# A change to a kernel

A Trainium2 kernel in raw Bass. Each change is traced through the code before it is run; then its result is given, and at the end why.

## The inputs

From the reference program:

~~~python
kernel_name = 'mk_xattn_ffn_d1_seqx_r2_4c7ecb'
~~~

The reference program's inputs, by name, type and shape:

~~~text
x: float32 [16, 512, 512]
ctx_1024: float32 [16, 77, 512]
L0_xattn_w_sim: float32 [1536]
L0_xattn_b_sim: float32 [1]
L0_xattn_W_qv: float32 [2048, 512]
L0_xattn_b_qv: float32 [512]
L0_ffn_W1: float32 [512, 2048]
L0_ffn_b1: float32 [2048]
L0_ffn_quantum_phases: float32 [2048]
L0_ffn_quantum_weights_real: float32 [2048]
L0_ffn_quantum_weights_imag: float32 [2048]
L0_ffn_W2: float32 [2048, 512]
L0_ffn_b2: float32 [512]
~~~

## The kernel

This version passes the check below. Parts that the changes do not touch are left out, as marked.

~~~python
from contextlib import ExitStack
import numpy as np
import concourse.bass as bass
from concourse import mybir
ALU = mybir.AluOpType
ACT = mybir.ActivationFunctionType
AX = mybir.AxisListType
F32 = mybir.dt.float32
F32R = mybir.dt.float32r
P = 128
TWO_PI = 2 * np.pi
TURN = 1 / TWO_PI
# ... lines 13 to 19 left out
def xattn_ffn(nc, x, ctx_rows, w_sim, b_sim, W_qv, b_qv, W1, b1, theta, w_real, w_imag, W2, b2, out):
    B, R, D = x.shape
    J = ctx_rows.shape[1]
    F = W1.shape[1]
    C = D // P
    RT = R // P
    FT = F // P
    CR = 112
# ... lines 28 to 34 stand in the diff
    out_rows = out.rearrange("b (t p) d -> b p t d", p=P)
    ctx_flat = ctx_rows.rearrange("b j d -> (b j) d")
    w1_dram = W1.rearrange("(c p) f -> p c f", p=P)
    w2_dram = W2.rearrange("(f p) d -> f p d", p=P)
    wqv_dram = W_qv.rearrange("(q c p) d -> q p c d", q=4, p=P)
    w2_split = nc.dram_tensor("w2_split", [FT, P, 2 * D], F32).ap()
    wq_split = nc.dram_tensor("wq_split", [C, P, 2 * D], F32).ap()
    hq_split = nc.dram_tensor("hq_split", [B * J, 2 * D], F32).ap()
    hqw_split = nc.dram_tensor("hqw_split", [B * J, 2 * D], F32).ap()
    g_split = nc.dram_tensor("g_split", [P, 2 * C, B * J], F32).ap()
    v_dram = nc.dram_tensor("v_dram", [B * J, 1], F32).ap()
    with ExitStack() as ctx:
        def sb(name, shape, dt=F32):
            return ctx.enter_context(nc.sbuf_tensor(name, shape, dt))
        def psum(name, shape):
            return ctx.enter_context(nc.psum_tensor(name, shape, F32))
        def sem(name):
            return ctx.enter_context(nc.semaphore(name))
        acc = psum("acc", [P, RT, D])
        hid = psum("hid", [P, 2, R])
        mis = psum("mis", [P, 2, 512])
        w1_sb = sb("w1_sb", [P, C, F])
        w1s = sb("w1s", [P, 2, 2, C, P], F32R)
        w2s = sb("w2s", [P, 4, 2, D], F32R)
# ... lines 59 to 61 left out
        T = sb("T", [P, 2, 2, C, R], F32R)
        X = sb("X", [P, 2, RT, D])
        xin = sb("xin", [P, 2, D])
        h2 = sb("h2", [P, 2, R])
        ph = sb("ph", [P, 2, R])
        kk = sb("kk", [P, R])
# ... lines 68 to 79 stand in the diff
        hqs = sb("hqs", [P, 2, D], F32R)
# ... lines 81 to 87 stand in the diff
        kth = sb("kth", [P, FT])
        arg = sb("arg", [P, 2, FT])
        trig = sb("trig", [P, 2, FT])
# ... lines 91 to 97 stand in the diff
        mscale = sb("mscale", [P, RT, 3])
        quarter = sb("quarter", [P, RT])
# ... lines 100 to 110 left out
        hb = sb("hb", [P, C])
        s_const = sem("s_const"); s_w1 = sem("s_w1"); s_w03 = sem("s_w03"); s_ident0 = sem("s_ident0")
# ... lines 113 to 124 stand in the diff
        act_hi = sem("act_hi"); act_lo = sem("act_lo"); ffn2_done = sem("ffn2_done")
        a_evac = sem("a_evac"); b_evac = sem("b_evac"); out_stored = sem("out_stored")
        ctx_in = sem("ctx_in"); xin_in = [sem(f"xin_in{i}") for i in range(2)]; x_in = sem("x_in")
        wq_in = [sem(f"wq_in{i}") for i in range(2)]
        st1 = sem("st1"); mo1 = sem("mo1"); rs1 = sem("rs1"); xn1 = sem("xn1"); tr1 = sem("tr1")
        t1_hi = sem("t1_hi"); t1_lo = sem("t1_lo"); sim_done = sem("sim_done"); simt_done = sem("simt_done")
        simr_done = sem("simr_done"); rmax_done = sem("rmax_done"); shift_done = sem("shift_done")
        exp_done = sem("exp_done"); rsum_done = sem("rsum_done"); rrec_done = sem("rrec_done")
        prob_done = sem("prob_done"); mbc_done = sem("mbc_done"); gmax_done = sem("gmax_done")
        ebc_done = sem("ebc_done"); erec_done = sem("erec_done"); at_done = sem("at_done")
        at_hi = sem("at_hi"); at_lo = sem("at_lo"); hqh_done = sem("hqh_done"); full_done = sem("full_done")
        hbr_done = sem("hbr_done"); hb_done = sem("hb_done")
        w0t_done = sem("w0t_done"); w0_hi = sem("w0_hi"); w0_lo = sem("w0_lo")
        prt_done = sem("prt_done"); pr_hi = sem("pr_hi"); pr_lo = sem("pr_lo")
        chunk_done = sem("chunk_done"); att_done = sem("att_done")
# ... lines 140 to 142 left out
        def need(eng, s, count):
            if isinstance(count, int) and count <= 0:
                return
            eng.wait_ge(s, count)
        def settle(eng):
            eng.wait_ge(s_ident, 1)
        def batches(eng, attention_first, body, rest):
            attention_first()
            body(0, 0, True, False)
            with eng.Fori(0, (B - 2) // 2) as i:
                body(2 * i + 1, 1, False, False)
# ... lines 154 to 159 stand in the diff
            col = lambda v: v.rearrange("(t p) -> t p", p=P)
            at = lambda k, n: tmp_w[k:k + n, 0:P]
            row = lambda v, n: v.rearrange("(a d) -> a d", a=1).to_broadcast([n, D])
            sp.dma_start(X[:, 1], wqv_dram[1]).then_inc(s_w1q_raw, 16)
            consts = [(at(0, FT), col(theta)), (at(FT, FT), col(w_real)), (at(2 * FT, FT), col(w_imag)),
                      (at(3 * FT, FT), col(b1)), (at(4 * FT, C), col(w_sim[0:D])),
                      (at(4 * FT + C, C), col(w_sim[2 * D:3 * D])),
                      (bsim[:], b_sim.rearrange("(a d) -> a d", a=1).to_broadcast([P, 1])),
# ... lines 168 to 210 stand in the diff
                sp.dma_start(w2s[:, f % 4].bitcast(F32).rearrange("p a d -> p (a d)"), w2_split[f]
                             ).then_inc(w2_in[f % 4], 16)
            def ctx_load(n):
# ... lines 214 to 220 stand in the diff
                             ).then_inc(ctx_in, 16)
            def xin_load(n, t):
                if t < 2:
                    need(sp, tr2, RT * n - 2 + t + 1)
                else:
                    sp.wait_ge(tr1, RT * n + t - 1)
                sp.dma_start(xin[:, t % 2], x_rows[bass.ds(n, 1), :, t].rearrange("b p d -> (b p) d")
                             ).then_inc(xin_in[t % 2], 16)
# ... lines 229 to 232 left out
            def wq_load(n, c):
                if c < 2:
                    need(sp, att_done, RT * n)
                else:
                    sp.wait_ge(chunk_done, (C - 1) * n + c - 1)
                sp.dma_start(wqs[:, c % 2].bitcast(F32).rearrange("p a d -> p (a d)"), wq_split[c]
                             ).then_inc(wq_in[c % 2], 16)
            def store(b, par):
                sp.wait_ge(b_evac, RT * (b + 1))
# ... lines 242 to 267 stand in the diff
                    if f == 5:
                        x_load(n, pn)
                    if f == NA - 2:
                        wq_load(n, 0)
                        wq_load(n, 1)
                    if f == NA:
# ... lines 274 to 280 left out
        def _(pe):
            def three(dst, w_hi, w_lo, m_hi, m_lo, start, stop, done=None):
                pe.matmul(dst, w_hi, m_hi, start=start, stop=False)
                pe.matmul(dst, w_hi, m_lo, start=False, stop=False)
                mm = pe.matmul(dst, w_lo, m_hi, start=False, stop=stop)
                if done is not None:
                    mm.then_inc(done, 1)
            pe.wait_ge(s_ident, 1)
# ... lines 289 to 309 stand in the diff
                need(pe, h2_done, g - 1)
                if f == 0:
                    pe.wait_ge(t2_lo, RT * (b + 1))
                w = w1s[:, f % 2]
                for c in range(C):
                    three(hid[:, f % 2], w[:, 0, c], w[:, 1, c], T[:, par, 0, c], T[:, par, 1, c],
# ... lines 316 to 330 left out
            def transpose_rows(n, t, ready, done, left):
                pe.wait_ge(ready, RT * n + t + 1)
                need(pe, *left)
                for c in range(C):
                    tr = pe.transpose(mis[:, t % 2, c * P:(c + 1) * P], xin[:, t % 2, c * P:(c + 1) * P], ident[:])
# ... lines 336 to 346 left out
            def sim_rows(n):
                pe.wait_ge(simt_done, n + 1)
                for t in range(RT):
                    tr = pe.transpose(mis[:, 1, t * J:(t + 1) * J], simt[:, t * P:(t + 1) * P], ident[0:J, 0:J])
                tr.then_inc(simr_done, 1)
            def spread_max(n):
                pe.wait_ge(rmax_done, n + 1)
                for t in range(RT):
                    tr = pe.transpose(mis[:, 0, t * P:(t + 1) * P], rmax[:, t:t + 1].to_broadcast([P, P]), ident[:])
                tr.then_inc(mbc_done, 1)
            def prob_turn(n):
                pe.wait_ge(prob_done, n + 1)
                for t in range(RT):
                    tr = pe.transpose(mis[0:J, 1, t * P:(t + 1) * P], prob[:, t], ident[:])
                tr.then_inc(at_done, 1)
            def hq_hat(n, c):
# ... lines 363 to 367 left out
                hq = hqs[0:J, :, c * P:(c + 1) * P]
# ... lines 369 to 408 left out
            def body(b, par, first, last):
                n, pn = b + 1, 1 - par
                for f in range(FT):
                    hidden(b, f, par)
                    if not last:
# ... lines 414 to 418 left out
                            tr_first(n, 3)
                        if f == 4:
# ... lines 421 to 447 stand in the diff
            batches(pe, attention_first, body, rest)
        @block.scalar
        def _(sc):
            for c in range(C):
                if c == 0:
                    sc.wait_ge(s_w1q_raw, 16)
# ... lines 454 to 474 stand in the diff
                nc.scalar.copy(w1s[:, f % 2, 0], w1_sb[:, :, f * P:(f + 1) * P]).then_inc(w1_hi, 1)
            def phase_and_hidden(b, f):
                g = FT * b + f
                sc.wait_ge(hid_done, g + 1)
                need(sc, q_done, g - 1)
                nc.scalar.activation(ph[:, f % 2], hid[:, f % 2], ACT.Identity, bias=hbias[:, f:f + 1],
                                     scale=HSCALE).then_inc(t_done, 1)
                need(sc, act_lo, g - 1)
                nc.scalar.activation(h2[:, f % 2], hid[:, f % 2], ACT.Identity, bias=b1c[:, f:f + 1],
                                     scale=1.0).then_inc(h2_done, 1)
            def relu_high(g, f):
                sc.wait_ge(q_done, g + 1)
                need(sc, ffn2_done, g - 3)
                nc.scalar.activation(act[:, f % 4, 0], h2[:, f % 2], ACT.Relu).then_inc(act_hi, 1)
            def sine(b, f):
                sc.wait_ge(r_done, FT * b + f + 1)
                nc.scalar.activation(ph[:, f % 2], ph[:, f % 2], ACT.Sin, scale=TWO_PI_BELOW).then_inc(s_done, 1)
            def turned_high(n, t, par, ready, done):
                sc.wait_ge(ready, RT * n + t + 1)
                nc.scalar.copy(T[:, par, 0, :, t * P:(t + 1) * P],
# ... lines 495 to 501 stand in the diff
                nc.scalar.activation(prob[:], prob[:], ACT.Exp).then_inc(exp_done, 1)
                sc.wait_ge(gmax_done, n + 1)
                nc.scalar.activation(e_bc[:], mis[:, 0], ACT.Exp, bias=gmax[:], scale=1.0, accum_out=esum[:]
                                     ).then_inc(ebc_done, 1)
            def prob_high(n):
                sc.wait_ge(at_done, n + 1)
                nc.scalar.copy(at_s[:, 0], mis[0:J, 1]).then_inc(at_hi, 1)
            def w0_high(n, c):
                sc.wait_ge(w0t_done, C * n + c + 1)
# ... lines 511 to 523 stand in the diff
                for t in range(RT):
                    turned_high(0, t, 0, tr2, t2_hi)
                sc.wait_ge(s_w1, 16)
                w1_high(0, 0, True)
                w1_high(1, 1, True)
            def body(b, par, first, last):
                n, pn = b + 1, 1 - par
                for f in range(FT):
# ... lines 532 to 543 left out
                    if f == 3:
                        turned_high(n, 2, pn, tr1, t1_hi)
                        turned_high(n, 3, pn, tr1, t1_hi)
                    if f == 4:
                        sim_bias(n)
                    if f == 6:
# ... lines 550 to 566 stand in the diff
                relu_high(FT * B - 1, FT - 1)
            batches(sc, attention_first, body, rest)
        @block.vector
        def _(ve):
# ... lines 571 to 575 left out
            def low(dst, value, high):
                return ve.tensor_tensor(dst, value, high.bitcast(F32), ALU.subtract)
# ... lines 578 to 593 left out
            link(ve.tensor_tensor(camp[:], trig[:, 1], wre[:], ALU.mult))
            link(ve.tensor_tensor(kth[:], trig[:, 0], wim[:], ALU.mult))
            link(ve.tensor_tensor(camp[:], camp[:], kth[:], ALU.add))
            link(ve.scalar_tensor_tensor(out=camp[:], in0=camp[:], scalar=0.1, in1=wim[:],
                                         op0=ALU.mult, op1=ALU.mult))
# ... lines 599 to 622 stand in the diff
                ve.scalar_tensor_tensor(out=h2[:, f % 2], in0=ph[:, f % 2], scalar=camp[:, f:f + 1],
                                        in1=h2[:, f % 2], op0=ALU.mult, op1=ALU.add).then_inc(q_done, 1)
            def reduce_phase(b, f):
                g = FT * b + f
                ve.wait_ge(t_done, g + 1)
                need(ve, r_done, g)
                ve.tensor_scalar(kk[:], ph[:, f % 2], ROUND, -ROUND, ALU.add, ALU.add).then_inc(k_done, 1)
                ve.wait_ge(k_done, g + 1)
                ve.tensor_tensor(ph[:, f % 2], ph[:, f % 2], kk[:], ALU.subtract).then_inc(r_done, 1)
# ... lines 632 to 636 left out
            def stats_first(n, t):
                ve.wait_ge(xin_in[t % 2], 16 * (RT // 2 * n + t // 2 + 1))
                ve.bn_stats(st[:, t], xin[:, t % 2]).then_inc(st1, 1)
            def norm_first(n, t):
                ve.wait_ge(rs1, RT // 2 * n + t // 2 + 1)
                ve.tensor_scalar(xin[:, t % 2], xin[:, t % 2], mv[:, t, 1:2], rstd[:, t:t + 1],
                                 ALU.subtract, ALU.mult).then_inc(xn1, 1)
# ... lines 644 to 654 left out
            def probabilities(n):
# ... lines 656 to 662 left out
                ve.tensor_tensor(prob[:], prob[:], rrec[:].unsqueeze(2).to_broadcast([P, RT, J]), ALU.mult
# ... lines 664 to 666 left out
            def prob_low(n):
                ve.wait_ge(at_hi, n + 1)
# ... lines 669 to 677 stand in the diff
                ve.wait_ge(erec_done, n + 1)
                ve.tensor_scalar(hb[:], hb_raw[:], erec[:], None, ALU.mult).then_inc(hb_done, 1)
            def w0_chunk(n, c):
                if c == 0:
                    ve.wait_ge(hb_done, n + 1)
                need(ve, w0_lo, C * n + c)
                ve.scalar_tensor_tensor(out=tmp_w[:], in0=w3_sb[:, c], scalar=hb[:, c:c + 1], in1=w0_sb[:, c],
                                        op0=ALU.mult, op1=ALU.add).then_inc(w0t_done, 1)
            def w0_low(n, c):
                ve.wait_ge(w0_hi, C * n + c + 1)
# ... lines 688 to 704 stand in the diff
                w0_chunk(n, c)
                pr_chunk(n, c)
                w0_low(n, c)
                pr_low_(n, c)
            def evacuate(par, t, done):
                ve.tensor_tensor(X[:, par, t], X[:, par, t], acc[:, t], ALU.add).then_inc(done, 1)
# ... lines 711 to 715 left out
            def stats_second(n, par):
                for t in range(RT):
                    ve.wait_ge(x2_done, RT * n + t + 1)
                    ve.bn_stats(st[:, t], X[:, par, t]).then_inc(st2, 1)
            def norm_second(n, par, t):
                ve.wait_ge(rs2, n + 1)
                if t >= 2:
                    ve.wait_ge(tr2, RT * n + t - 1)
                ve.tensor_scalar(xin[:, t % 2], X[:, par, t], mv[:, t, 1:2], rstd[:, t:t + 1],
                                 ALU.subtract, ALU.mult).then_inc(xn2, 1)
# ... lines 726 to 730 left out
            def add_last_part(b, par, whole):
                ve.wait_ge(ffn2_done, FT * (b + 1))
                if whole:
                    ve.wait_ge(xb2_done, b + 1)
                else:
                    ve.wait_ge(a_evac, RT * (b + 1))
                for t in range(RT):
                    evacuate(par, t, b_evac)
# ... lines 739 to 759 left out
            def body(b, par, first, last):
                n, pn = b + 1, 1 - par
                for f in range(FT):
# ... lines 763 to 789 stand in the diff
                    if f == 5:
                        row_max(n)
                    if f == 6:
# ... lines 793 to 816 stand in the diff
                g = FT * B - 1
                sine_term(g, FT - 1)
                relu_low(g, FT - 1)
                add_last_part(B - 1, (B - 1) % 2, True)
            batches(ve, attention_first, body, rest)
        @block.gpsimd
        def _(po):
            po.memset(ident[:], 0.0).then_inc(s_ident0, 1)
            po.memset(mhalf[:], -0.5).then_inc(s_mhalf, 1)
            po.memset(eps_t[:], EPS).then_inc(s_mhalf, 1)
            po.memset(quarter[:], 0.25).then_inc(s_mhalf, 1)
            po.memset(mscale[:, :, 0:2], 0.5).then_inc(s_mhalf, 1)
            po.memset(mscale[:, :, 2:3], 1.0 / D).then_inc(s_mhalf, 1)
# ... lines 830 to 838 stand in the diff
                po.wait_ge(w1_hi, g + 1)
                po.tensor_tensor(w1s[:, f % 2, 1], w1_sb[:, :, f * P:(f + 1) * P], w1s[:, f % 2, 0].bitcast(F32),
                                 ALU.subtract).then_inc(w1_lo, 1)
            def moments(t0, t1, stats_done, stats_count, step, count, done):
                po.wait_ge(stats_done, stats_count)
                halves = st[:, t0:t1].rearrange("p t (h k) -> p t h k", h=2)
                po.tensor_tensor(mv[:, t0:t1], halves[:, :, 0], halves[:, :, 1], ALU.add).then_inc(step, 1)
                po.tensor_tensor(dev[:, t0:t1], halves[:, :, 0, 1], halves[:, :, 1, 1], ALU.subtract).then_inc(step, 1)
                po.wait_ge(step, count - 3)
# ... lines 848 to 850 left out
                po.tensor_tensor(dev[:, t0:t1], dev[:, t0:t1], quarter[:, t0:t1], ALU.mult).then_inc(step, 1)
                po.wait_ge(step, count)
                po.tensor_tensor(vareps[:, t0:t1], mv[:, t0:t1, 2], dev[:, t0:t1], ALU.add).then_inc(step, 1)
                po.wait_ge(step, count + 1)
                po.tensor_tensor(vareps[:, t0:t1], vareps[:, t0:t1], eps_t[:, t0:t1], ALU.add).then_inc(step, 1)
                po.wait_ge(step, count + 2)
                po.tensor_tensor(rstd[:, t0:t1], vareps[:, t0:t1], mhalf[:, t0:t1], ALU.pow).then_inc(done, 1)
            def deviation_first(n, half):
# ... lines 859 to 873 stand in the diff
                po.tensor_tensor(X[:, par], X[:, par], bqv_bc[:].unsqueeze(1).to_broadcast([P, RT, D]), ALU.add
                                 ).then_inc(xb_done, 1)
            def add_b2(n, par):
                po.wait_ge(xn2, RT * (n + 1))
                po.tensor_tensor(X[:, par], X[:, par], b2_bc[:].unsqueeze(1).to_broadcast([P, RT, D]), ALU.add
                                 ).then_inc(xb2_done, 1)
            def attention_first():
# ... lines 881 to 890 stand in the diff
                w1_low(0, 0)
                w1_low(1, 1)
            def body(b, par, first, last):
# ... lines 894 to 918 stand in the diff
                        add_b2(n, pn)
            batches(po, attention_first, body, lambda: None)
# ... lines 921 to 938 left out
~~~

## The check

Each version is built for the chip and then run in the instruction-level simulator with its race detector on. The run must end, and the outputs must be finite and agree with the reference within bounds. A version can fail by a data race, a semaphore race, a deadlock, NaN or inf, wrong values, a read of memory that it has not written, or a refusal by the build. The simulator fills memory that was never written with NaN and refuses most reads of bytes that still belong to an earlier tile.

## Change 1, to the kernel above

~~~diff
--- before.py
+++ after.py
@@ -28,7 +28,7 @@
     CN = B * J // CR
     NV = 4 * FT + 2 * C
     LAG = 3
-    NA = 9
+    NA = 10
     HSCALE = float(0.1 * TURN)
     assert R == 512 and D == 512 and CN * CR == B * J and FT % 4 == 0 and B % 2 == 0
     x_rows = x.rearrange("b (t p) d -> b p t d", p=P)
@@ -68,12 +68,11 @@
         act = sb("act", [P, 4, 2, R], F32R)
         prs = sb("prs", [P, 2, 2, R], F32R)
         w0s = sb("w0s", [P, 2, 2, D], F32R)
-        full = sb("full", [P, R])
+        full = sb("full", [P, C, R])
         tmp_w = sb("tmp_w", [P, D])
-        tmp_p = sb("tmp_p", [P, R])
         bqv_bc = sb("bqv_bc", [P, D])
         b2_bc = sb("b2_bc", [P, D])
-        simt = sb("simt", [J, R])
+        simt = tmp_w[0:J]
         prob = sb("prob", [P, RT, J])
         at_s = sb("at_s", [J, 2, R], F32R)
         e_bc = sb("e_bc", [P, R])
@@ -81,7 +80,7 @@
         hqw = sb("hqw", [P, 2, D], F32R)
         gs = sb("gs", [P, 2 * C, J], F32R)
         ident = sb("ident", [P, P])
-        vj = sb("vj", [P, 1])
+        vj = sb("vj", [P, 2])
         cols = sb("cols", [P, NV])
         phase, wre, wim, b1c = (cols[:, k * FT:(k + 1) * FT] for k in range(4))
         w1c, w3c = (cols[:, 4 * FT + k * C:4 * FT + (k + 1) * C] for k in range(2))
@@ -91,7 +90,7 @@
         hbias = sb("hbias", [P, FT])
         camp = sb("camp", [P, FT])
         bsim = sb("bsim", [P, 1])
-        vraw = sb("vraw", [P, 1])
+        vraw = sb("vraw", [P, 2])
         st = sb("st", [P, RT, 6])
         mv = sb("mv", [P, RT, 3])
         dev = sb("dev", [P, RT])
@@ -113,12 +112,12 @@
         s_ident = sem("s_ident"); s_chain = sem("s_chain"); s_args = sem("s_args"); s_trig = sem("s_trig")
         s_consts = sem("s_consts"); s_mhalf = sem("s_mhalf"); s_cols = sem("s_cols"); s_w1q_raw = sem("s_w1q_raw")
         s_w1q_hi = sem("s_w1q_hi"); s_w1q_lo = sem("s_w1q_lo")
-        c_raw = sem("c_raw"); c_hqhi = sem("c_hqhi"); c_hqlo = sem("c_hqlo"); c_vr = sem("c_vr"); c_v = sem("c_v")
-        c_stored = sem("c_stored"); c_tr = sem("c_tr"); c_thi = sem("c_thi"); c_tlo = sem("c_tlo")
+        c_raw = [sem(f"c_raw{i}") for i in range(2)]; c_hqhi = sem("c_hqhi"); c_hqlo = sem("c_hqlo"); c_vr = sem("c_vr"); c_v = sem("c_v")
+        c_stored = [sem(f"c_stored{i}") for i in range(2)]; c_tr = sem("c_tr"); c_thi = sem("c_thi"); c_tlo = sem("c_tlo")
         c_g = sem("c_g"); c_ghi = sem("c_ghi"); c_glo = sem("c_glo"); c_mm = sem("c_mm")
         c_whi = sem("c_whi"); c_wlo = sem("c_wlo")
-        r_raw = [sem(f"r_raw{i}") for i in range(2)]; r_hi = sem("r_hi"); r_lo = sem("r_lo")
-        r_stored = [sem(f"r_stored{i}") for i in range(2)]
+        r_raw = [sem(f"r_raw{i}") for i in range(4)]; r_hi = sem("r_hi"); r_lo = sem("r_lo")
+        r_stored = [sem(f"r_stored{i}") for i in range(4)]
         w1_hi = sem("w1_hi"); w1_lo = sem("w1_lo"); w2_in = [sem(f"w2_in{i}") for i in range(4)]
         hid_done = sem("hid_done"); t_done = sem("t_done"); h2_done = sem("h2_done"); k_done = sem("k_done")
         r_done = sem("r_done"); s_done = sem("s_done"); q_done = sem("q_done")
@@ -154,6 +153,19 @@
                 body(2 * i + 2, 0, False, False)
             body(B - 1, (B - 1) % 2, False, True)
             rest()
+        def context_steps(eng, step):
+            step(0, 0, 0, False)
+            step(1, 0, 1, False)
+            with eng.Fori(1, CN // 2) as i:
+                step(2 * i, i, 0, False)
+                step(2 * i + 1, i, 1, False)
+            step(CN - 1, CN // 2, 0, True)
+        c_rows = [X[0:CR, 0, q] for q in range(2)]
+        c_split = [hqs[0:CR], prs[0:CR, 0]]
+        c_turned = [act[:, 2 * q, :, 0:C * CR] for q in range(2)]
+        c_gfull = [ph[:, q, 0:C * CR] for q in range(2)]
+        c_gsplit = [act[:, 2 * q + 1, :, 0:C * CR] for q in range(2)]
+        c_product = [hqw[0:CR], prs[0:CR, 1]]
         block = ctx.enter_context(nc.Block())
         @block.sync
         def _(sp):
@@ -168,43 +180,46 @@
                       (e_bc[:], row(w_sim[D:2 * D], P)), (bqv_bc[:], row(b_qv, P)), (b2_bc[:], row(b2, P))]
             for dst, src in consts:
                 sp.dma_start(dst, src).then_inc(s_const, 16)
-            with sp.Fori(0, CN) as i:
-                need(sp, c_hqlo, i)
-                need(sp, c_vr, i)
-                need(sp, c_tr, i)
-                sp.dma_start(X[0:CR, 0, 0], ctx_flat[bass.ds(i * CR, CR), :]).then_inc(c_raw, 16)
-                sp.wait_ge(c_hqlo, i + 1)
-                sp.dma_start(hq_split[bass.ds(i * CR, CR), :],
-                             hqs[0:CR].bitcast(F32).rearrange("p a d -> p (a d)")).then_inc(c_stored, 16)
+            def rows_in(s, q):
+                if not (isinstance(s, int) and s < 2):
+                    need(sp, c_hqlo, s - 1)
+                    need(sp, c_vr, s - 1)
+                    need(sp, c_tr, s - 1)
+                sp.dma_start(c_rows[q], ctx_flat[bass.ds(s * CR, CR), :]).then_inc(c_raw[q], 16)
+            def rows_step(s, i, q, last):
+                if not last:
+                    rows_in(s + 1, 1 - q)
+                rows = bass.ds(s * CR, CR)
+                sp.wait_ge(c_hqlo, s + 1)
+                sp.dma_start(hq_split[rows, :], c_split[q].bitcast(F32).rearrange("p a d -> p (a d)")
+                             ).then_inc(c_stored[q], 16)
                 settle(sp)
-                sp.wait_ge(c_v, i + 1)
-                sp.dma_start(v_dram[bass.ds(i * CR, CR), :], vj[0:CR]).then_inc(c_stored, 16)
-                sp.wait_ge(c_glo, i + 1)
+                sp.wait_ge(c_v, s + 1)
+                sp.dma_start(v_dram[rows, :], vj[0:CR, q:q + 1]).then_inc(c_stored[q], 16)
+                sp.wait_ge(c_glo, s + 1)
                 for a in range(2):
-                    sp.dma_start(g_split[:, a * C:(a + 1) * C, bass.ds(i * CR, CR)],
-                                 act[:, 1, a, 0:C * CR].bitcast(F32).rearrange("p (c j) -> p c j", c=C)
-                                 ).then_inc(c_stored, 16)
-                sp.wait_ge(c_wlo, i + 1)
-                sp.dma_start(hqw_split[bass.ds(i * CR, CR), :],
-                             hqw[0:CR].bitcast(F32).rearrange("p a d -> p (a d)")).then_inc(c_stored, 16)
+                    sp.dma_start(g_split[:, a * C:(a + 1) * C, rows],
+                                 c_gsplit[q][:, a].bitcast(F32).rearrange("p (c j) -> p c j", c=C)
+                                 ).then_inc(c_stored[q], 16)
+                sp.wait_ge(c_wlo, s + 1)
+                sp.dma_start(hqw_split[rows, :], c_product[q].bitcast(F32).rearrange("p a d -> p (a d)")
+                             ).then_inc(c_stored[q], 16)
+            rows_in(0, 0)
+            context_steps(sp, rows_step)
             sp.dma_start(w0_sb[:], wqv_dram[0]).then_inc(s_w03, 16)
             sp.dma_start(w3_sb[:], wqv_dram[3]).then_inc(s_w03, 16)
-            sp.dma_start(w1_sb[:], w1_dram).then_inc(s_w1, 16)
-            def weight_in(k, src):
-                need(sp, r_lo, k - 1)
-                sp.dma_start(X[:, 0, 2 + k % 2], src).then_inc(r_raw[k % 2], 16)
-            def weight_out(k, dst):
+            def weight_in(k):
+                if k < 4:
+                    sp.wait_ge(s_w1q_lo, C)
+                else:
+                    sp.wait_ge(r_lo, k - 3)
+                sp.dma_start(X[:, 1, k % 4], wqv_dram[2, :, k] if k < C else w2_dram[k - C]
+                             ).then_inc(r_raw[k % 4], 16)
+            def weight_out(k):
                 sp.wait_ge(r_lo, k + 1)
-                sp.dma_start(dst, w2s[:, k % 2].bitcast(F32).rearrange("p a d -> p (a d)")
-                             ).then_inc(r_stored[k % 2], 16)
-            for k in range(C + FT + 1):
-                if k < C + FT:
-                    weight_in(k, wqv_dram[2, :, k] if k < C else w2_dram[k - C])
-                if k >= 1:
-                    weight_out(k - 1, wq_split[k - 1] if k - 1 < C else w2_split[k - 1 - C])
-            sp.wait_ge(c_stored, 16 * 5 * CN)
-            for a in range(2):
-                sp.wait_ge(r_stored[a], 16 * (C + FT) // 2)
+                sp.dma_start(wq_split[k] if k < C else w2_split[k - C],
+                             w2s[:, k % 4].bitcast(F32).rearrange("p a d -> p (a d)")
+                             ).then_inc(r_stored[k % 4], 16)
             def w2_load(b, f):
                 g = FT * b + f
                 need(sp, ffn2_done, g - 3)
@@ -214,7 +229,7 @@
                 need(sp, att_done, RT * n)
                 rows = bass.ds(n * J, J)
                 sp.dma_start(gs[:].bitcast(F32), g_split[:, :, rows]).then_inc(ctx_in, 16)
-                sp.dma_start(vj[0:J], v_dram[rows, :]).then_inc(ctx_in, 16)
+                sp.dma_start(vj[0:J, 0:1], v_dram[rows, :]).then_inc(ctx_in, 16)
                 sp.dma_start(hqs[0:J].bitcast(F32).rearrange("p a d -> p (a d)"), hq_split[rows, :]
                              ).then_inc(ctx_in, 16)
                 sp.dma_start(hqw[0:J].bitcast(F32).rearrange("p a d -> p (a d)"), hqw_split[rows, :]
@@ -242,26 +257,43 @@
                 sp.dma_start(out_rows[bass.ds(b, 1)].rearrange("b p t d -> (b p) t d"), X[:, par]
                              ).then_inc(out_stored, 16)
             def attention_first():
-                ctx_load(0)
                 xin_load(0, 0)
                 xin_load(0, 1)
+                for q in range(2):
+                    sp.wait_ge(c_stored[q], 16 * 5 * ((CN + 1 - q) // 2))
+                ctx_load(0)
                 x_load(0, 0)
+                for k in range(4):
+                    weight_in(k)
                 xin_load(0, 2)
                 xin_load(0, 3)
-                for c in range(C):
+                for k in range(C + FT):
+                    weight_out(k)
+                    if k + 4 < C + FT:
+                        weight_in(k + 4)
+                    if k == 7:
+                        for c in range(2):
+                            sp.wait_ge(r_stored[c], 16)
+                            wq_load(0, c)
+                sp.dma_start(w1_sb[:], w1_dram).then_inc(s_w1, 16)
+                for c in range(2, C):
+                    sp.wait_ge(r_stored[c], 16)
                     wq_load(0, c)
+                for a in range(4):
+                    sp.wait_ge(r_stored[a], 16 * (C + FT) // 4)
             def body(b, par, first, last):
                 n, pn = b + 1, 1 - par
                 for f in range(FT):
+                    if f == 0 and not last:
+                        xin_load(n, 0)
+                        xin_load(n, 1)
                     w2_load(b, f)
+                    if f == 0 and not last:
+                        ctx_load(n)
                     if f == 3 and not first:
                         store(b - 1, pn)
                     if last:
                         continue
-                    if f == 0:
-                        xin_load(n, 0)
-                        xin_load(n, 1)
-                        ctx_load(n)
                     if f == 1:
                         xin_load(n, 2)
                         xin_load(n, 3)
@@ -289,21 +321,24 @@
             pe.wait_ge(s_const, 160)
             pe.transpose(hid[:, 0, 0:NV], tmp_w[0:NV, 0:P], ident[0:NV, 0:NV]).then_inc(s_cols, 1)
             pe.wait_ge(s_w1q_lo, C)
-            with pe.Fori(0, CN) as i:
-                pe.wait_ge(c_raw, 16 * i + 16)
-                need(pe, c_tlo, i)
-                need(pe, c_g, C * i)
+            def turn_and_multiply(s, i, q, last):
+                pe.wait_ge(c_raw[q], 16 * i + 16)
+                if not (isinstance(s, int) and s < 2):
+                    need(pe, c_tlo, s - 1)
+                    need(pe, c_g, C * (s - 1))
                 for c in range(C):
-                    tr = pe.transpose(mis[:, 0, c * CR:(c + 1) * CR], X[0:CR, 0, 0, c * P:(c + 1) * P],
+                    tr = pe.transpose(mis[:, q, c * CR:(c + 1) * CR], c_rows[q][:, c * P:(c + 1) * P],
                                       ident[0:CR, 0:CR])
                 tr.then_inc(c_tr, 1)
-                pe.wait_ge(c_tlo, i + 1)
-                need(pe, c_wlo, i)
+                pe.wait_ge(c_tlo, s + 1)
+                if not (isinstance(s, int) and s < 2):
+                    need(pe, c_wlo, s - 1)
                 for c in range(C):
-                    hq = act[:, 0, :, c * CR:(c + 1) * CR]
+                    hq = c_turned[q][:, :, c * CR:(c + 1) * CR]
                     w = T[:, 0, :, c]
-                    three(mis[0:CR, 1], hq[:, 0], hq[:, 1], w[:, 0], w[:, 1], c == 0, c == C - 1,
+                    three(hid[0:CR, q], hq[:, 0], hq[:, 1], w[:, 0], w[:, 1], c == 0, c == C - 1,
                           c_mm if c == C - 1 else None)
+            context_steps(pe, turn_and_multiply)
             def hidden(b, f, par):
                 g = FT * b + f
                 pe.wait_ge(w1_lo, g + 1)
@@ -421,27 +456,27 @@
                             sim(n, pn)
                         if f == 5:
                             sim_rows(n)
-                        if f == 6:
-                            spread_max(n)
                         if f == 7:
                             prob_turn(n)
-                        if f == 8:
+                        if f == NA - 1:
                             hq_hat(n, 0)
                         if f == NA:
                             products(n, pn, False)
                             continue
                         if f == NA + 1:
                             second(b, NA - LAG, False)
-                        if f == NA + 4:
+                        if f == NA + 3:
                             tr_second(n, 0)
                             tr_second(n, 1)
-                        if f == NA + 5:
+                        if f == NA + 4:
                             tr_second(n, 2)
                             tr_second(n, 3)
                     if f >= LAG:
                         second(b, f - LAG, last)
                     elif not first:
                         second(b - 1, FT + f - LAG, False)
+                    if f == 5 and not last:
+                        spread_max(n)
             def rest():
                 for f in range(FT - LAG, FT):
                     second(B - 1, f, True)
@@ -454,21 +489,27 @@
                 nc.scalar.copy(T[:, 0, 0, c], X[:, 1, c]).then_inc(s_w1q_hi, 1)
             sc.wait_ge(s_args, 1)
             nc.scalar.activation(trig[:], arg[:], ACT.Sin).then_inc(s_trig, 1)
-            with sc.Fori(0, CN) as i:
-                sc.wait_ge(c_raw, 16 * i + 16)
-                need(sc, c_stored, 80 * i)
-                nc.scalar.copy(hqs[0:CR, 0], X[0:CR, 0, 0]).then_inc(c_hqhi, 1)
-                sc.wait_ge(c_tr, i + 1)
-                need(sc, c_mm, i)
-                nc.scalar.copy(act[:, 0, 0, 0:C * CR], mis[:, 0, 0:C * CR]).then_inc(c_thi, 1)
-                sc.wait_ge(c_g, C * i + C)
-                nc.scalar.copy(act[:, 1, 0, 0:C * CR], kk[:, 0:C * CR]).then_inc(c_ghi, 1)
-                sc.wait_ge(c_mm, i + 1)
-                nc.scalar.copy(hqw[0:CR, 0], mis[0:CR, 1]).then_inc(c_whi, 1)
-            for k in range(C + FT):
-                sc.wait_ge(r_raw[k % 2], 16 * (k // 2 + 1))
-                need(sc, r_stored[k % 2], 16 * (k // 2))
-                nc.scalar.copy(w2s[:, k % 2, 0], X[:, 0, 2 + k % 2]).then_inc(r_hi, 1)
+            def high_parts(s, i, q, last):
+                sc.wait_ge(c_raw[q], 16 * i + 16)
+                need(sc, c_stored[q], 80 * i)
+                nc.scalar.copy(c_split[q][:, 0], c_rows[q]).then_inc(c_hqhi, 1)
+                sc.wait_ge(c_tr, s + 1)
+                need(sc, c_mm, s - 1)
+                nc.scalar.copy(c_turned[q][:, 0], mis[:, q, 0:C * CR]).then_inc(c_thi, 1)
+                need(sc, c_glo, s - 1)
+                for c in range(2):
+                    nc.scalar.activation(c_gfull[q][:, c * CR:(c + 1) * CR], mis[:, q, c * CR:(c + 1) * CR],
+                                         ACT.Identity, bias=w1c[:, c:c + 1], scale=w3c[:, c:c + 1]
+                                         ).then_inc(c_g, 1)
+                sc.wait_ge(c_g, C * s + C)
+                nc.scalar.copy(c_gsplit[q][:, 0], c_gfull[q]).then_inc(c_ghi, 1)
+                sc.wait_ge(c_mm, s + 1)
+                nc.scalar.copy(c_product[q][:, 0], hid[0:CR, q]).then_inc(c_whi, 1)
+            context_steps(sc, high_parts)
+            def weight_high(k):
+                sc.wait_ge(r_raw[k % 4], 16 * (k // 4 + 1))
+                need(sc, r_stored[k % 4], 16 * (k // 4))
+                nc.scalar.copy(w2s[:, k % 4, 0], X[:, 1, k % 4]).then_inc(r_hi, 1)
             def w1_high(g, f, fresh):
                 if not fresh:
                     sc.wait_ge(hid_done, g - 1)
@@ -495,7 +536,7 @@
                                mis[:, t % 2].rearrange("p (c r) -> p c r", c=C)).then_inc(done, 1)
             def sim_bias(n):
                 sc.wait_ge(sim_done, n + 1)
-                nc.scalar.activation(simt[:], mis[0:J, 0], ACT.Identity, bias=vj[0:J], scale=1.0
+                nc.scalar.activation(simt[:], mis[0:J, 0], ACT.Identity, bias=vj[0:J, 0:1], scale=1.0
                                      ).then_inc(simt_done, 1)
             def exponentials(n):
                 sc.wait_ge(shift_done, n + 1)
@@ -511,13 +552,21 @@
                 nc.scalar.copy(w0s[:, c % 2, 0], tmp_w[:]).then_inc(w0_hi, 1)
             def pr_high(n, c):
                 sc.wait_ge(prt_done, C * n + c + 1)
-                nc.scalar.copy(prs[:, c % 2, 0], tmp_p[:]).then_inc(pr_hi, 1)
+                nc.scalar.copy(prs[:, c % 2, 0], full[:, c]).then_inc(pr_hi, 1)
             def attention_first():
                 for t in range(RT):
                     turned_high(0, t, 0, tr1, t1_hi)
+                    weight_high(2 * t)
+                    weight_high(2 * t + 1)
                 sim_bias(0)
+                for k in range(8, 12):
+                    weight_high(k)
                 exponentials(0)
+                for k in range(12, 16):
+                    weight_high(k)
                 prob_high(0)
+                for k in range(16, C + FT):
+                    weight_high(k)
                 for c in range(C):
                     w0_high(0, c)
                     pr_high(0, c)
@@ -550,17 +599,17 @@
                         exponentials(n)
                     if f == 7:
                         prob_high(n)
-                    if f == 8:
+                    if f == NA - 1:
                         w0_high(n, 0)
                         pr_high(n, 0)
                     if f == NA:
                         for c in range(1, C):
                             w0_high(n, c)
                             pr_high(n, c)
-                    if f == NA + 4:
+                    if f == NA + 3:
                         turned_high(n, 0, pn, tr2, t2_hi)
                         turned_high(n, 1, pn, tr2, t2_hi)
-                    if f == NA + 5:
+                    if f == NA + 4:
                         turned_high(n, 2, pn, tr2, t2_hi)
                         turned_high(n, 3, pn, tr2, t2_hi)
             def rest():
@@ -599,24 +648,25 @@
             for c in range(C):
                 ve.wait_ge(s_w1q_hi, c + 1)
                 low(T[:, 0, 1, c], X[:, 1, c], T[:, 0, 0, c]).then_inc(s_w1q_lo, 1)
-            with ve.Fori(0, CN) as i:
-                ve.wait_ge(c_raw, 16 * i + 16)
-                need(ve, c_stored, 80 * i)
-                ve.tensor_tensor_reduce(out=tmp_w[0:CR], in0=X[0:CR, 0, 0], in1=e_bc[0:CR], scale=1.0, scalar=0.0,
-                                        op0=ALU.mult, op1=ALU.add, accum_out=vraw[0:CR]).then_inc(c_vr, 1)
-                ve.wait_ge(c_hqhi, i + 1)
-                low(hqs[0:CR, 1], X[0:CR, 0, 0], hqs[0:CR, 0]).then_inc(c_hqlo, 1)
-                ve.wait_ge(c_vr, i + 1)
-                ve.tensor_tensor(vj[0:CR], vraw[0:CR], bsim[0:CR], ALU.add).then_inc(c_v, 1)
-                ve.wait_ge(c_thi, i + 1)
-                low(act[:, 0, 1, 0:C * CR], mis[:, 0, 0:C * CR], act[:, 0, 0, 0:C * CR]).then_inc(c_tlo, 1)
-                for c in range(C):
-                    ve.tensor_scalar(kk[:, c * CR:(c + 1) * CR], mis[:, 0, c * CR:(c + 1) * CR], w3c[:, c:c + 1],
-                                     w1c[:, c:c + 1], ALU.mult, ALU.add).then_inc(c_g, 1)
-                ve.wait_ge(c_ghi, i + 1)
-                low(act[:, 1, 1, 0:C * CR], kk[:, 0:C * CR], act[:, 1, 0, 0:C * CR]).then_inc(c_glo, 1)
-                ve.wait_ge(c_whi, i + 1)
-                low(hqw[0:CR, 1], mis[0:CR, 1], hqw[0:CR, 0]).then_inc(c_wlo, 1)
+            def low_parts(s, i, q, last):
+                ve.wait_ge(c_raw[q], 16 * i + 16)
+                need(ve, c_stored[q], 80 * i)
+                need(ve, c_vr, s)
+                ve.tensor_tensor_reduce(out=tmp_w[0:CR], in0=c_rows[q], in1=e_bc[0:CR], scale=1.0, scalar=0.0,
+                                        op0=ALU.mult, op1=ALU.add, accum_out=vraw[0:CR, q:q + 1]
+                                        ).then_inc(c_vr, 1)
+                ve.wait_ge(c_thi, s + 1)
+                low(c_turned[q][:, 1], mis[:, q, 0:C * CR], c_turned[q][:, 0]).then_inc(c_tlo, 1)
+                ve.tensor_tensor(vj[0:CR, q:q + 1], vraw[0:CR, q:q + 1], bsim[0:CR], ALU.add).then_inc(c_v, 1)
+                ve.wait_ge(c_g, C * s + 2)
+                for c in range(2, C):
+                    ve.tensor_scalar(c_gfull[q][:, c * CR:(c + 1) * CR], mis[:, q, c * CR:(c + 1) * CR],
+                                     w3c[:, c:c + 1], w1c[:, c:c + 1], ALU.mult, ALU.add).then_inc(c_g, 1)
+                ve.wait_ge(c_ghi, s + 1)
+                low(c_gsplit[q][:, 1], c_gfull[q], c_gsplit[q][:, 0]).then_inc(c_glo, 1)
+                ve.wait_ge(c_whi, s + 1)
+                low(c_product[q][:, 1], hid[0:CR, q], c_product[q][:, 0]).then_inc(c_wlo, 1)
+            context_steps(ve, low_parts)
             ve.wait_ge(s_w03, 32)
             def sine_term(g, f):
                 ve.wait_ge(s_done, g + 1)
@@ -669,9 +719,9 @@
                 low(at_s[:, 1], mis[0:J, 1], at_s[:, 0]).then_inc(at_lo, 1)
             def row_mean(n):
                 for c in range(C):
-                    ve.wait_ge(full_done, 2 * C * n + c + 1)
-                    need(ve, pr_lo if c == 0 else hbr_done, C * n + c)
-                    ve.tensor_tensor_reduce(out=tmp_p[:], in0=full[:], in1=e_bc[:], scale=1.0, scalar=0.0,
+                    ve.wait_ge(full_done, C * n + c + 1)
+                    need(ve, w0_lo if c == 0 else hbr_done, C * n + c)
+                    ve.tensor_tensor_reduce(out=tmp_w[:], in0=full[:, c], in1=e_bc[:], scale=1.0, scalar=0.0,
                                             op0=ALU.mult, op1=ALU.add, accum_out=hb_raw[:, c:c + 1]
                                             ).then_inc(hbr_done, 1)
                 ve.wait_ge(hbr_done, C * (n + 1))
@@ -688,17 +738,10 @@
                 low(w0s[:, c % 2, 1], tmp_w[:], w0s[:, c % 2, 0]).then_inc(w0_lo, 1)
             def pr_chunk(n, c):
                 ve.wait_ge(hqh_done, C * n + c + 1)
-                ve.wait_ge(full_done, 2 * C * n + C + c + 1)
-                if c >= 2:
-                    ve.wait_ge(chunk_done, (C - 1) * n + c - 1)
-                if c == 0:
-                    ve.wait_ge(hbr_done, C * (n + 1))
-                else:
-                    ve.wait_ge(pr_lo, C * n + c)
-                ve.tensor_tensor(tmp_p[:], mis[:, c % 2], full[:], ALU.mult).then_inc(prt_done, 1)
+                ve.tensor_tensor(full[:, c], mis[:, c % 2], full[:, c], ALU.mult).then_inc(prt_done, 1)
             def pr_low_(n, c):
                 ve.wait_ge(pr_hi, C * n + c + 1)
-                low(prs[:, c % 2, 1], tmp_p[:], prs[:, c % 2, 0]).then_inc(pr_lo, 1)
+                low(prs[:, c % 2, 1], full[:, c], prs[:, c % 2, 0]).then_inc(pr_lo, 1)
             def chunk(n, c):
                 if c >= 2:
                     ve.wait_ge(chunk_done, (C - 1) * n + c - 1)
@@ -763,27 +806,37 @@
                     g = FT * b + f
                     if f == NA and not last:
                         add_first_part(b, par)
+                    if f == 3 and not first:
+                        add_last_part(b - 1, pn, False)
+                    if f == 0 and not last:
+                        stats_first(n, 0)
+                        stats_first(n, 1)
+                    if f == 1 and not last:
+                        norm_first(n, 0)
+                        norm_first(n, 1)
+                    if f == 3 and not last:
+                        norm_first(n, 2)
+                        norm_first(n, 3)
+                    if f == NA + 1 and not last:
+                        stats_second(n, pn)
+                    if f == NA + 3 and not last:
+                        norm_second(n, pn, 0)
+                        norm_second(n, pn, 1)
+                    if f == NA + 4 and not last:
+                        norm_second(n, pn, 2)
+                        norm_second(n, pn, 3)
                     reduce_phase(b, f)
                     if f > 0 or not first:
                         sine_term(g - 1, (f - 1) % FT)
                         relu_low(g - 1, (f - 1) % FT)
-                    if f == 3 and not first:
-                        add_last_part(b - 1, pn, False)
                     if last:
                         continue
-                    if f == 0:
-                        stats_first(n, 0)
-                        stats_first(n, 1)
-                        norm_first(n, 0)
-                        norm_first(n, 1)
                     if f == 1:
                         turned_low(n, 0, pn, t1_hi, t1_lo)
                         turned_low(n, 1, pn, t1_hi, t1_lo)
                     if f == 2:
                         stats_first(n, 2)
                         stats_first(n, 3)
-                        norm_first(n, 2)
-                        norm_first(n, 3)
                     if f == 3:
                         turned_low(n, 2, pn, t1_hi, t1_lo)
                         turned_low(n, 3, pn, t1_hi, t1_lo)
@@ -793,24 +846,18 @@
                         probabilities(n)
                     if f == 7:
                         prob_low(n)
+                    if f == NA - 2:
                         row_mean(n)
-                    if f == 8:
+                    if f == NA - 1:
                         chunk(n, 0)
                     if f == NA:
                         for c in range(1, C):
                             chunk(n, c)
                         add_attention(n, pn)
-                    if f == NA + 1:
-                        stats_second(n, pn)
                     if f == NA + 3:
-                        norm_second(n, pn, 0)
-                        norm_second(n, pn, 1)
-                    if f == NA + 4:
                         turned_low(n, 0, pn, t2_hi, t2_lo)
                         turned_low(n, 1, pn, t2_hi, t2_lo)
-                        norm_second(n, pn, 2)
-                        norm_second(n, pn, 3)
-                    if f == NA + 5:
+                    if f == NA + 4:
                         turned_low(n, 2, pn, t2_hi, t2_lo)
                         turned_low(n, 3, pn, t2_hi, t2_lo)
             def rest():
@@ -830,9 +877,14 @@
             po.wait_ge(s_ident0, 1)
             po.affine_select(out=ident[:], in_=ident[:], compare_op=ALU.not_equal, fill=1.0, base=0,
                              pattern=[[-1, P]], channel_multiplier=1).then_inc(s_ident, 1)
-            for k in range(C + FT):
+            def rows_low(s, i, q, last):
+                po.wait_ge(c_hqhi, s + 1)
+                po.tensor_tensor(c_split[q][:, 1], c_rows[q], c_split[q][:, 0].bitcast(F32), ALU.subtract
+                                 ).then_inc(c_hqlo, 1)
+            context_steps(po, rows_low)
+            def weight_low(k):
                 po.wait_ge(r_hi, k + 1)
-                po.tensor_tensor(w2s[:, k % 2, 1], X[:, 0, 2 + k % 2], w2s[:, k % 2, 0].bitcast(F32), ALU.subtract
+                po.tensor_tensor(w2s[:, k % 4, 1], X[:, 1, k % 4], w2s[:, k % 4, 0].bitcast(F32), ALU.subtract
                                  ).then_inc(r_lo, 1)
             po.wait_ge(s_mhalf, 5)
             def w1_low(g, f):
@@ -859,15 +911,11 @@
                 moments(2 * half, 2 * half + 2, st1, RT * n + 2 * half + 2, mo1, 7 * (2 * n + half) + 5, rs1)
             def deviation_second(n):
                 moments(0, RT, st2, RT * (n + 1), mo2, 7 * n + 5, rs2)
-            def whole(n, k, c, par):
-                if k == 0:
-                    need(po, prt_done, C * n)
+            def whole(n, c, par):
+                if c == 0:
+                    need(po, pr_lo, C * n)
                     po.wait_ge(t1_lo, RT * (n + 1))
-                elif k <= C:
-                    po.wait_ge(hbr_done, C * n + k)
-                else:
-                    po.wait_ge(prt_done, C * n + k - C)
-                po.tensor_tensor(full[:], T[:, par, 0, c].bitcast(F32), T[:, par, 1, c].bitcast(F32), ALU.add
+                po.tensor_tensor(full[:, c], T[:, par, 0, c].bitcast(F32), T[:, par, 1, c].bitcast(F32), ALU.add
                                  ).then_inc(full_done, 1)
             def add_bqv(n, par):
                 po.wait_ge(x_in, 16 * (n + 1))
@@ -881,10 +929,15 @@
                 po.wait_ge(s_const, 160)
                 deviation_first(0, 0)
                 deviation_first(0, 1)
-                for k in range(2 * C):
-                    whole(0, k, k % C, 0)
-                    if k == C:
-                        add_bqv(0, 0)
+                for k in range(8):
+                    weight_low(k)
+                for c in range(C):
+                    whole(0, c, 0)
+                for k in range(8, 16):
+                    weight_low(k)
+                add_bqv(0, 0)
+                for k in range(16, C + FT):
+                    weight_low(k)
                 deviation_second(0)
                 add_b2(0, 0)
                 po.wait_ge(s_w1, 16)
@@ -894,25 +947,19 @@
                 n, pn = b + 1, 1 - par
                 for f in range(FT):
                     g = FT * b + f
+                    if f == 0 and not last:
+                        deviation_first(n, 0)
                     if f < FT - 2 or not last:
                         w1_low(g + 2, (f + 2) % FT)
                     if last:
                         continue
-                    if f == 0:
-                        deviation_first(n, 0)
                     if f == 2:
                         deviation_first(n, 1)
-                    if f == 6:
-                        whole(n, 0, 0, pn)
-                    if f == 7:
-                        for k in range(1, C):
-                            whole(n, k, k, pn)
-                    if f == 8:
-                        whole(n, C, 0, pn)
+                    if f in (4, 5):
+                        for c in range(2):
+                            whole(n, 2 * (f - 4) + c, pn)
+                    if f == NA - 3:
                         add_bqv(n, pn)
-                    if f == NA:
-                        for k in range(C + 1, 2 * C):
-                            whole(n, k, k - C, pn)
                     if f == NA + 1:
                         deviation_second(n)
                     if f == NA + 4:
~~~

### Trace

1. Hunks in order.
- NA goes from 9 to 10. `full` becomes [P, C, R], `tmp_p` goes, and `simt` becomes `tmp_w[0:J]`. `vj` and `vraw` gain a second column.
- `c_raw` and `c_stored` become pairs; `r_raw` and `r_stored` become fours.
- `context_steps` and the aliases `c_rows`, `c_split`, `c_turned`, `c_gfull`, `c_gsplit` and `c_product` are new, over X, hqs, prs, act, ph and hqw.
- SP: pipelined row loop; weight splitting moves into `attention_first`; `xin_load` comes earlier.
- PE: context step over `mis[:, q]` and `hid[0:CR, q]`; later steps shift.
- ScalarE: `high_parts` takes two of the four affine pieces; `weight_high` is interleaved.
- VectorE: `low_parts`; `row_mean`, `pr_chunk` and `pr_low_` use tmp_w and full; body is reordered.
- GpSimd: `rows_low`, `weight_low`, and `whole` once per chunk.

2. Context loop shape. The calls are s=0 (q=0, i=0), s=1 (q=1, i=0), pairs 2i and 2i+1 for i from 1 to CN//2−1, then CN−1 with q=0, i=CN//2. This covers every step once when CN is odd. With CN=7: 0, 1, 2, 3, 4, 5, 6. The final waits `16 * 5 * ((CN + 1 - q) // 2)` give 320 and 240, which matches four and three steps of five DMAs. CN itself is not printed as a number.

3. Row buffers. `rows_in(S)` waits for c_hqlo, c_vr and c_tr at S−1, so steps up to S−2 are finished. Row S goes in slot S%2, whose last user was S−2; ScalarE's read precedes c_hqlo through c_hqhi. For S=0 and 1 both slots are fresh. Closed by `need(sp, c_tr, s - 1)` and its neighbours.

4. Reuse of staging buffers. `c_split`, `c_gsplit` and `c_product` are rewritten after `need(..., c_stored[q], 80 * i)`, which at s=4 asks for 160, all ten DMAs of steps 0 and 2. `c_turned` is guarded by c_mm at s−1, and `c_gfull` by c_glo at s−1. PE rewrites `mis[:, q]` after c_tlo at s−1 and c_g at C(s−1); `hid[:, q]` after c_wlo at s−1. All cover step s−2.

5. Is c_g, now incremented by two engines, ambiguous? At s=2 ScalarE has already waited in s=1 for c_g ≥ 8, then adds two to reach 10. VectorE waits `C * s + 2` = 10 and only then adds two, to 12. ScalarE waits 12. Each level has one possible set of increments.

6. Do ScalarE and VectorE meet in one bank? ScalarE's `copy(c_turned[q][:, 0], mis[:, q, 0:C * CR])` increments c_thi and then, after c_glo at s−1, runs two activations that read `mis[:, q]`. VectorE waits `c_thi, s + 1` and runs `low(c_turned[q][:, 1], mis[:, q, 0:C * CR], ...)`. At s=0 the c_glo need is −1, so nothing holds the activations. Both then read one 2 KiB bank on the same partitions. The Trainium skill's PSUM page states that ScalarE-read against VectorE-read on one bank and quadrant raises PSUM_COLLISION. The wait `c_g, C * s + 2` comes after `low`, so it orders only the later tensor_scalar pieces. The earlier loop kept ScalarE, after its copy, out of mis until c_g. This is an unordered bank conflict; whether the detector reports read against read is not printed.

7. `vraw` on VectorE. The writer is `tensor_tensor_reduce(... accum_out=vraw[0:CR, q:q + 1]).then_inc(c_vr, 1)`. The reader is `tensor_tensor(vj[0:CR, q:q + 1], vraw[0:CR, q:q + 1], ...)`. The removed line between them is `ve.wait_ge(c_vr, i + 1)`. At s=0, `need(ve, c_vr, 0)` is no wait at all; at s=2 it asks for 2, the steps before.

8. Does anything else order them? The waits between are `c_thi, s + 1` only. c_thi comes from ScalarE after c_raw, c_stored, c_tr, c_mm; c_tr comes from PE after c_raw, c_tlo and c_g of earlier steps. None of these waits for c_vr at s+1. `low` stands between, on the same queue. The VectorE page says a same-engine read after write is not made safe by DRAIN; it also measured that one intervening VectorE operation removed the stale value on the chip. That is a timing observation, not a semaphore order.

9. What do the printed lines show about such pairs? `reduce_phase` waits `k_done` before reading kk, and waits `r_done, g` before rewriting kk although several VectorE instructions lie between. `add_last_part` waits `a_evac` long after its own engine's evacuations. `need(ve, c_vr, s)` in the new step guards tmp_w across many instructions. The kernel treats VectorE order as needing semaphores, so the vraw pair stands unordered in every step, including the first.

10. Attention reuse of tmp_w and full. `row_mean` waits w0_lo or hbr_done before each rewrite of tmp_w but the first of batch 0, and ends on hbr_done at C(n+1), so `pr_chunk` may overwrite `full[:, c]` in place. `whole` waits pr_lo at C·n before refilling. `chunk` keeps the chunk_done wait for c ≥ 2, which guards prs. For simt, the reads by `sim_rows` precede simr_done, on which the row maximum depends by name; that waiting line is left out.

11. Is there a deadlock in the first attention? SP issues weights 0 to 3, then `xin_load(0, 2)` on tr1 ≥ 1, then 3 on tr1 ≥ 2. Pool runs both `deviation_first` calls before `weight_low(0)`, so the norms proceed. ScalarE reaches `weight_high(4)` after tr1 = 3; SP loads 4 after `weight_out(0)`. At k=7 the r_stored waits need only the first store of slots 0 and 1. w1 is loaded before the chunk_done waits of `wq_load(0, 2)`. No cycle appears.

12. Body shifts. PE turns at 13 and 14 follow `norm_second` at 13 and 14, and VectorE's wait on tr2 at 14 is met by PE's step 13. `spread_max` at 5 waits rmax_done, reached by VectorE's step 5, after `sim_rows` earlier in PE's step 5. `hid` and h2 counts are untouched.

13. Weighing. The vraw read follows its write with no semaphore on any schedule, from the first context step; the shared bank in step 6 follows right after it and falls under the same heading. No deadlock or build refusal was found. The remaining doubt is whether the detector accepts VectorE queue order across one intervening instruction. The forecast is a data race, vraw first.

Verdict before the run: it fails with a data race (chance of passing: 24 in 100).

### Result

The version failed with a data race.

~~~text
PsumBankConflict: PSUM bank conflict (core 0): DVE READ(mis) and the earlier Activation READ(mis) both use PSUM bank 6, partitions 0-31, and nothing orders them: the earlier instruction is Activation instruction #9 and engine DVE is only synchronized with Activation instructions through #7.
Prior Instruction I-3657 : ACT Activation out=[dt.float32@ph_set+112:[[1024, 128], [1, 112]]] in=[dt.float32@mis_set+112:[[1024, 128], [1, 112]], dt.float32@cols_set+65:[[72, 128], [1, 1]], dt.float32@cols_set+69:[[72, 128], [1, 1]], 0] func=ActivationFunctionType.Identity  update:S[c_g]++1
Current Instruction I-4881 : DVE TensorTensor wait:S[c_thi]>=1 out=[dt.float32r@act_set+512:[[4096, 128], [1, 448]]] in=[dt.float32@mis_set:[[1024, 128], [1, 448]], dt.float32@act_set:[[4096, 128], [1, 448]]] op=AluOpType.subtract  update:S[c_tlo]++1
~~~

## Trying a fix

Step 6 found the reported fault: after copy and `c_thi`, ScalarE's `mis` activation (#9) is unordered against VectorE's `low` waiting `c_thi` >= 1, both in bank 6. Activations need `c_tlo` at s + 1. Steps 7 and 8 give another missing order, `vraw`, mended by restoring its `c_vr` wait.

~~~diff
--- before.py
+++ after.py
@@ -498,4 +498,5 @@
                 nc.scalar.copy(c_turned[q][:, 0], mis[:, q, 0:C * CR]).then_inc(c_thi, 1)
                 need(sc, c_glo, s - 1)
+                sc.wait_ge(c_tlo, s + 1)
                 for c in range(2):
                     nc.scalar.activation(c_gfull[q][:, c * CR:(c + 1) * CR], mis[:, q, c * CR:(c + 1) * CR],
@@ -658,4 +659,5 @@
                 ve.wait_ge(c_thi, s + 1)
                 low(c_turned[q][:, 1], mis[:, q, 0:C * CR], c_turned[q][:, 0]).then_inc(c_tlo, 1)
+                ve.wait_ge(c_vr, s + 1)
                 ve.tensor_tensor(vj[0:CR, q:q + 1], vraw[0:CR, q:q + 1], bsim[0:CR], ALU.add).then_inc(c_v, 1)
                 ve.wait_ge(c_g, C * s + 2)
~~~

Both ScalarE activations now follow `low` through `c_tlo`, and `c_g` already puts VectorE's two pieces after them. `low` needs only the earlier `c_thi`, so no cycle forms, and each `c_tlo` level follows the previous ScalarE wait. The `c_vr` wait orders `vraw`. The run stopped in the first context step, so attention and the reordered body remain untested, partly behind left-out lines; a later race is the main risk. Chance of passing: 77 in 100.

The patched version passed the check.

The run confirms that ordering the activations after `low` clears the bank conflict; on a chip the patched version was not run. It cures the fault and gives up the unsafe overlap of reads. "Activations need `c_tlo` at s + 1" is too strong: holding `low` until `c_g` reaches C·s + 2 orders the reads too. `low` does not need "only" `c_thi`: `c_raw`, `c_stored` and `c_vr` waits precede it. The `c_vr` wait was not tested alone.

## Why change 1 failed

The rule is the message's, and the Trainium skill's PSUM page states it too: two engines may not access one bank and quadrant at once, reads included.

The original kernel had ScalarE wait `c_g, C * i + C` after its copy, and VectorE did all four affine pieces, so its `c_thi` wait sufficed.

A chip could be harmed where the two reads overlap in time: the page gives status 1004, and says that colliding readers mostly get wrong data.

The trace in hindsight. The verdict, a data race, was right. Step 6 found the reported fault.

Step 13 is false on order: "the shared bank in step 6 follows right after it", and "vraw first". In `low_parts`, `low` on `mis` is issued before the `vj` tensor_tensor that reads `vraw`, so the bank conflict comes first.

The result settles step 6's doubt: the detector does report read against read. It leaves the doubt of steps 8 and 13 open, since the `vraw` pair was never run unordered without the bank conflict. The patched version orders that pair with `ve.wait_ge(c_vr, s + 1)`.

Step 2 used an assumed CN of 7, and step 10 rested partly on a left-out wait for `simr_done`.

To carry over. When work on PSUM is split between two engines, check that every pair of their accesses to one bank and quadrant is ordered by semaphores in one direction or the other, directly or through a third engine, even where both only read. An increment on an engine's earlier read does not cover its later reads.
